# A change to a kernel

A Trainium2 kernel in Tile for eight cores. Each change is traced through the code before it is run; then its result is given, and at the end why.

## The inputs

From the reference program:

~~~python
kernel_name = 'mk_flamingo_gated_d1_seqx_r4_231fa4'
~~~

The reference program's inputs, by name, type and shape, before any split over the cores:

~~~text
x: bfloat16 [8, 512, 256]
ctx_1024: bfloat16 [8, 512, 256]
g_xattn: bfloat16 [1]
g_ffn: bfloat16 [1]
L0_xattn_Wq: bfloat16 [256, 256]
L0_xattn_Wkv: bfloat16 [256, 512]
L0_xattn_Wout: bfloat16 [256, 256]
L0_xattn_bout: bfloat16 [256]
L0_ffn_w_red: bfloat16 [256, 16]
L0_ffn_wg: bfloat16 [8, 16]
L0_ffn_w1: bfloat16 [8, 256, 1024]
L0_ffn_b1: bfloat16 [8, 1024]
L0_ffn_w2: bfloat16 [8, 1024, 256]
L0_ffn_b2: bfloat16 [8, 256]
~~~

## The kernel

This version passes the check below.

~~~python
import concourse.bass as bass
import concourse.tile as tile
from concourse import mybir
from concourse.libnrt import PhysicalAddress
from concourse.replica_groups import get_dma_mask_from_physical, logical_to_physical_core_id
F32 = mybir.dt.float32
BF = mybir.dt.bfloat16
F16 = mybir.dt.float16
I32 = mybir.dt.int32
ALU = mybir.AluOpType
ACTF = mybir.ActivationFunctionType
AX = mybir.AxisListType
ENG = mybir.EngineType
GROUP = [list(range(8))]
SAFE = 75.0
class Meter:
    def __init__(self, engine, cost):
        self.engine, self.cost, self.t = engine, cost, 0.0
    def __getattr__(self, name):
        call = getattr(self.engine, name)
        if name in ("shape_register", "move_shape"):
            return call
        def metered(*a, **k):
            self.t += self.cost(a, k)
            return call(*a, **k)
        return metered
def free_size(ap):
    if not hasattr(ap, "shape"):
        return 64
    n = 1
    for d in ap.shape[1:]:
        n *= d
    return n
def dve_us(a, k):
    out = k.get("out", a[0] if a else None)
    return (100 + 0.7 * max(free_size(x) for x in [out, k.get("in_", out), k.get("in0", out)])) / 960
def pe_us(a, k):
    return max(0.025, free_size(k.get("rhs", a[0] if a else None)) / 1950 + 0.003)
def input_shard_spec():
    b = (("core_a", "core_b", "hbm"), None, None)
    return {"x": b, "ctx_1024": b}
def kernel(tc, ins, outs):
    nc = tc.nc
    V, S, G, T = Meter(nc.vector, dve_us), nc.scalar, nc.gpsimd, Meter(nc.tensor, pe_us)
    x_d = ins["x"].rearrange("o (j p) d -> p (o j) d", p=128)
    c_d = ins["ctx_1024"].rearrange("o (j p) d -> p (o j) d", p=128)
    from contextlib import ExitStack
    with ExitStack() as st:
        man = st.enter_context(ExitStack())
        man.enter_context(tc.manual_schedule(engines={ENG.PE, ENG.Activation, ENG.DVE, ENG.Pool}))
        cst = st.enter_context(tc.tile_pool(name="cst", bufs=1))
        wk = st.enter_context(tc.tile_pool(name="wk", bufs=1))
        psx = st.enter_context(ExitStack())
        ps = psx.enter_context(tc.tile_pool(name="ps", bufs=2, space=bass.MemoryType.PSUM))
        def big(name, dt=F32, shape=(128, 2, 512)):
            return ps.tile(list(shape), dt, name=name, tag="big", bufs=2)
        def one(name, dt=F32, shape=(128, 512)):
            return ps.tile(list(shape), dt, name=name, tag="one", bufs=3)
        x_sb = cst.tile([128, 4, 256], BF, name="x_sb")
        c_sb = cst.tile([128, 4, 256], BF, name="c_sb")
        wkv = cst.tile([128, 2, 512], BF, name="wkv")
        wq = cst.tile([128, 2, 256], BF, name="wq")
        wo = cst.tile([128, 2, 256], BF, name="wo")
        wred = cst.tile([128, 2, 16], BF, name="wred")
        wg = cst.tile([8, 16], BF, name="wg")
        b1 = cst.tile([128, 1024], BF, name="b1")
        b2 = cst.tile([128, 256], BF, name="b2")
        bo = cst.tile([128, 256], BF, name="bo")
        gx = cst.tile([128, 2], BF, name="gx")
        w1 = cst.tile([128, 8, 2, 1024], BF, name="w1")
        w2 = cst.tile([128, 8, 8, 256], BF, name="w2")
        nc.sync.dma_start(out=x_sb[:], in_=x_d)
        nc.scalar.dma_start(out=c_sb[:], in_=c_d)
        nc.sync.dma_start(out=wq[:], in_=ins["L0_xattn_Wq"][:, :].rearrange("(k p) f -> p k f", p=128))
        nc.scalar.dma_start(out=wkv[:], in_=ins["L0_xattn_Wkv"][:, :].rearrange("(k p) f -> p k f", p=128))
        zz = wk.tile([128, 512], BF, name="zz")
        V.memset(zz[:], 0.0)
        idb = cst.tile([128, 128], BF, name="idb")
        V.memset(idb[:], 1.0)
        G.affine_select(out=idb[:], in_=idb[:], pattern=[[-1, 128]], compare_op=ALU.is_equal, fill=0.0, base=0, channel_multiplier=1)
        mhalf = cst.tile([128, 4], F32, name="mhalf")
        V.memset(mhalf[:], -0.5)
        warm = wk.tile([128, 1], F32, name="warm")
        S.activation(warm[:], mhalf[:, 0:1], ACTF.Exp)
        hme = cst.tile([128, 8, 128], BF, name="hme")
        V.memset(hme[:], 1.0)
        G.affine_select(out=hme[:], in_=hme[:], pattern=[[-16, 8], [0, 128]], compare_op=ALU.is_ge, fill=0.0, base=0, channel_multiplier=1)
        G.affine_select(out=hme[:], in_=hme[:], pattern=[[16, 8], [0, 128]], compare_op=ALU.is_ge, fill=0.0, base=15, channel_multiplier=-1)
        vaug = cst.tile([128, 8, 16, 17], BF, name="vaug")
        V.memset(vaug[:, :, :, 16:17], 1.0)
        every = cst.tile([128, 4, 8, 256], BF, name="every")
        cc = st.enter_context(tc.collective(replica_groups=GROUP, shared_outs=[every[:]], sems=4))
        cT = cst.tile([128, 2, 512], BF, name="cT")
        xT = cst.tile([128, 2, 512], BF, name="xT")
        xn = cst.tile([128, 4, 256], BF, name="xn")
        kT = cst.tile([128, 2, 1024], BF, name="kT")
        qT = cst.tile([128, 2, 512], BF, name="qT")
        QE = {}
        mv4 = wk.tile([128, 4, 2], F32, name="mv4")
        st4 = wk.tile([128, 4, 6], F32, name="st4")
        rs4 = wk.tile([128, 4], F32, name="rs4")
        def ln1_stats(a, b):
            for j in range(a, b):
                V.bn_stats(out=st4[:, j], in_=x_sb[:, j])
            for j in range(a, b):
                V.bn_aggr(out=mv4[:, j], in_=st4[:, j])
            V.tensor_scalar(out=rs4[:, a:b], in0=mv4[:, a:b, 1], scalar1=1e-5, scalar2=None, op0=ALU.add)
            G.tensor_tensor(out=rs4[:, a:b], in0=rs4[:, a:b], in1=mhalf[:, a:b], op=ALU.pow)
        def ln1_norm(a, b):
            for j in range(a, b):
                V.tensor_scalar(out=xn[:, j], in0=x_sb[:, j], scalar1=mv4[:, j, 0:1], scalar2=rs4[:, j:j + 1], op0=ALU.subtract, op1=ALU.mult)
        def ln1_T(a, b):
            n = 128 * (b - a)
            p = one("ptx", BF, (128, 2, n))
            for j in range(a, b):
                for k in range(2):
                    T.transpose(p[:, k, 128 * (j - a):128 * (j - a) + 128], xn[:, j, 128 * k:128 * k + 128], idb[:])
            V.tensor_copy(xT[:, :, 128 * a:128 * b], p[:])
        def proj(dst, w, col, src, eng):
            n = src.shape[-1]
            p = one("pp")
            for k in range(2):
                T.matmul(p[:, 0:n], lhsT=w[:, k, col:col + 128], rhs=src[:, k], start=k == 0, stop=k == 1)
            if eng is S:
                S.copy(dst, p[:, 0:n])
            else:
                V.tensor_copy(dst, p[:, 0:n])
        def vproj(src, base, j0, m):
            p = one("pv")
            for jj in range(m):
                for k in range(2):
                    T.matmul(p[:, 256 * jj:256 * jj + 256], lhsT=src[:, k, 128 * (j0 + jj):128 * (j0 + jj) + 128], rhs=wkv[:, k, 256:512],
                             start=jj == 0 and k == 0, stop=k == 1, skip_group_check=True)
            V.tensor_copy(vaug[:, base:base + m, :, 0:16], p[:, 0:256 * m].rearrange("p (a h d) -> p a h d", a=m, h=16))
        def expand(t):
            QE[t] = cst.tile([128, 2, 8, 128], BF, name="QE", tag="QE", bufs=2)
            for hf in range(2):
                V.tensor_tensor(
                    out=QE[t][:, hf],
                    in0=qT[:, hf, 128 * t:128 * t + 128].unsqueeze(1).to_broadcast([128, 8, 128]),
                    in1=hme[:],
                    op=ALU.mult,
                )
                yield
        def busy(n):
            pf = big("pf")
            for i in range(n):
                T.matmul(pf[:, 0], lhsT=zz[:, 0:128], rhs=zz[:], start=True, stop=True)
        busy(6)
        pt = big("pt", BF, (128, 2, 512))
        for j in range(4):
            for k in range(2):
                T.transpose(pt[:, k, 128 * j:128 * j + 128], c_sb[:, j, 128 * k:128 * k + 128], idb[:])
        for k in range(2):
            S.copy(cT[:, k], pt[:, k])
        px = big("px", BF, (128, 4, 2, 128))
        xr = wk.tile([128, 4, 2, 128], BF, name="xr")
        for j in range(4):
            for k in range(2):
                T.transpose(px[:, j, k], x_sb[:, j, 128 * k:128 * k + 128], idb[:])
        S.copy(xr[:, 0:2], px[:, 0:2])
        ln1_stats(0, 1)
        ln1_norm(0, 1)
        ln1_T(0, 1)
        ln1_stats(1, 4)
        proj(kT[:, 0, 0:512], wkv, 0, cT, S)
        for hf in range(2):
            proj(qT[:, hf, 0:128], wq, 128 * hf, xT[:, :, 0:128], V)
        S.copy(xr[:, 2:4], px[:, 2:4])
        proj(kT[:, 1, 0:512], wkv, 128, cT, S)
        for _ in expand(0):
            pass
        ln1_norm(1, 4)
        def prologue_rest():
            vproj(cT, 0, 0, 2)
            ln1_T(1, 4)
            yield
            for hf in range(2):
                proj(kT[:, hf, 512:640], wkv, 128 * hf, xT[:, :, 0:128], V)
            vproj(xT, 4, 0, 1)
            yield
            vproj(cT, 2, 2, 2)
            yield
            for hf in range(2):
                proj(qT[:, hf, 128:512], wq, 128 * hf, xT[:, :, 128:512], V)
            yield
            yield from expand(1)
            for hf in range(2):
                proj(kT[:, hf, 640:1024], wkv, 128 * hf, xT[:, :, 128:512], V)
            yield
            vproj(xT, 5, 1, 1)
            vproj(xT, 6, 2, 2)
        G.memset(b1[:], 0.0)
        G.memset(b2[:], 0.0)
        nc.sync.dma_start(out=wred[:], in_=ins["L0_ffn_w_red"][:, :].rearrange("(k p) f -> p k f", p=128))
        nc.sync.dma_start(out=wg[:], in_=ins["L0_ffn_wg"][:, :])
        nc.sync.dma_start(out=gx[:, 0:1], in_=ins["g_xattn"][:].partition_broadcast(128))
        nc.sync.dma_start(out=gx[:, 1:2], in_=ins["g_ffn"][:].partition_broadcast(128))
        nc.sync.dma_start(out=bo[:], in_=ins["L0_xattn_bout"][:].partition_broadcast(128))
        nc.sync.dma_start(out=wo[:], in_=ins["L0_xattn_Wout"][:, :].rearrange("(k p) f -> p k f", p=128))
        nc.sync.dma_start(out=b1[0:8, :], in_=ins["L0_ffn_b1"][:, :])
        nc.sync.dma_start(out=b2[0:8, :], in_=ins["L0_ffn_b2"][:, :])
        for e in range(8):
            nc.sync.dma_start(out=w1[:, e], in_=ins["L0_ffn_w1"][e].rearrange("(k p) f -> p k f", p=128))
            nc.sync.dma_start(out=w2[:, e], in_=ins["L0_ffn_w2"][e].rearrange("(k p) f -> p k f", p=128))
        idf = cst.tile([128, 128], F32, name="idf")
        idh = cst.tile([128, 128], F16, name="idh")
        G.memset(idf[:], 1.0)
        G.affine_select(out=idf[:], in_=idf[:], pattern=[[-1, 128]], compare_op=ALU.is_equal, fill=0.0, base=0, channel_multiplier=1)
        V.tensor_copy(idh[:], idb[:])
        ones = cst.tile([128, 128], BF, name="ones")
        G.memset(ones[:], 1.0)
        ut = cst.tile([128, 128], BF, name="ut")
        G.affine_select(out=ut[:], in_=ones[:], pattern=[[1, 128]], compare_op=ALU.is_gt, fill=0.0, base=0, channel_multiplier=-1)
        iota = cst.tile([128, 384], F16, name="iota")
        G.iota(iota[:], pattern=[[1, 384]], base=0, channel_multiplier=0, allow_small_or_imprecise_dtypes=True)
        pid4 = cst.tile([128, 4], F32, name="pid4")
        G.iota(pid4[:], pattern=[[128, 4]], base=0, channel_multiplier=1, allow_small_or_imprecise_dtypes=True)
        io8 = cst.tile([128, 8], F32, name="io8")
        G.iota(io8[:], pattern=[[1, 8]], base=0, channel_multiplier=0, allow_small_or_imprecise_dtypes=True)
        ec = cst.tile([128, 8], F32, name="ec")
        G.memset(ec[:], 2.718281828459045)
        attn_slow = cst.tile([128, 4, 256], BF, name="attn_slow")
        G.memset(attn_slow[:], 0.0)
        flag_box = []
        def bound():
            sq = wk.tile([128, 4096], BF, name="sq", tag="hT", bufs=2)
            sqq = sq[:, 0:1024].rearrange("p (h t) -> p h t", h=2)
            sqk = sq[:, 1024:3072].rearrange("p (h t) -> p h t", h=2)
            for hf in range(2):
                V.tensor_tensor(out=sqk[:, hf], in0=kT[:, hf], in1=kT[:, hf], op=ALU.mult)
                V.tensor_tensor(out=sqq[:, hf], in0=qT[:, hf], in1=qT[:, hf], op=ALU.mult)
                yield
            yield
            pn = one("pn")
            n = 0
            for hf in range(2):
                for src, m in ((sqq, 4), (sqk, 8)):
                    for j in range(m):
                        c = (hf * 4 + j) * 8 if src is sqq else 64 + (hf * 8 + j) * 8
                        if n == 12:
                            yield
                        T.matmul(pn[:, c:c + 8], lhsT=src[:, hf, 128 * j:128 * j + 128], rhs=hme[:, :, 0], start=n == 0, stop=True, skip_group_check=True)
                        n += 1
            mx2 = wk.tile([128, 2], F32, name="mx2")
            V.reduce_max(out=mx2[:, 0:1], in_=pn[:, 0:64], axis=AX.X)
            V.reduce_max(out=mx2[:, 1:2], in_=pn[:, 64:192], axis=AX.X)
            yield
            pm = one("pm")
            for i in range(2):
                T.transpose(pm[0:1, 128 * i:128 * i + 128], mx2[:, i:i + 1], idf[:])
            mxa = wk.tile([1, 2], F32, name="mxa")
            V.reduce_max(out=mxa[:], in_=pm[0:1, 0:256].rearrange("p (a b) -> p a b", a=2), axis=AX.X)
            fl = wk.tile([1, 1], F32, name="fl")
            V.tensor_tensor(out=fl[:], in0=mxa[:, 0:1], in1=mxa[:, 1:2], op=ALU.mult)
            flb = wk.tile([128, 1], BF, name="flb")
            V.memset(flb[:], 0.0)
            V.tensor_scalar(out=flb[0:1, :], in0=fl[:], scalar1=(SAFE * 4.0) ** 2, scalar2=None, op0=ALU.is_gt)
            yield
            yield
            pf = one("pf")
            T.matmul(pf[:, 0:1], lhsT=ones[:], rhs=flb[:], start=True, stop=True)
            flag = wk.tile([128, 1], I32, name="flag")
            V.tensor_copy(flag[:], pf[:, 0:1])
            yield
            flag_box.append(flag)
        tg = wk.tile([128, 2], F32, name="tg")
        S.activation(tg[:], gx[:], ACTF.Tanh)
        x1 = cst.tile([128, 4, 256], F32, name="x1")
        gc = cst.tile([128, 2, 9], F32, name="gc")
        gcs = cst.tile([128, 2, 2, 9], BF, name="gcs")
        wgo = cst.tile([128, 2, 2, 9], BF, name="wgo")
        base9 = cst.tile([128, 4, 9], F32, name="base9")
        def gating_weights():
            for j in range(4):
                V.scalar_tensor_tensor(out=x1[:, j], in0=bo[:], scalar=tg[:, 0:1], in1=x_sb[:, j], op0=ALU.mult, op1=ALU.add)
            pc = one("pc")
            for k in range(2):
                T.matmul(pc[:, 0:16], lhsT=ones[:], rhs=wred[:, k, :], start=k == 0, stop=k == 1)
            yield
            csum = wk.tile([128, 16], F32, name="csum")
            V.tensor_scalar(out=csum[:], in0=pc[:, 0:16], scalar1=1.0 / 256, scalar2=None, op0=ALU.mult)
            wrc = wk.tile([128, 2, 16], F32, name="wrc")
            for k in range(2):
                V.tensor_tensor(out=wrc[:, k], in0=wred[:, k], in1=csum[:], op=ALU.subtract)
            wgf = wk.tile([8, 16], F32, name="wgf")
            wsq = wk.tile([8, 16], F32, name="wsq")
            wss = wk.tile([8, 1], F32, name="wss")
            half8 = wk.tile([8, 1], F32, name="half8")
            V.memset(half8[:], 0.5)
            V.tensor_copy(wgf[:], wg[:])
            V.tensor_tensor(out=wsq[:], in0=wgf[:], in1=wgf[:], op=ALU.mult)
            V.reduce_sum(out=wss[:], in_=wsq[:], axis=AX.X)
            G.tensor_tensor(out=wss[:], in0=wss[:], in1=half8[:], op=ALU.pow)
            yield
            yield
            V.tensor_scalar(out=wss[:], in0=wss[:], scalar1=1e-4, scalar2=None, op0=ALU.max)
            V.reciprocal(out=wss[:], in_=wss[:])
            V.tensor_scalar(out=wgf[:], in0=wgf[:], scalar1=wss[:], scalar2=None, op0=ALU.mult)
            yield
            pw = one("pw")
            T.transpose(pw[0:16, 0:8], wgf[:], idf[0:8, 0:8])
            for k in range(2):
                T.transpose(pw[0:16, 128 + 128 * k:256 + 128 * k], wrc[:, k], idf[:])
            yield
            wgT = wk.tile([16, 384], F32, name="wgT")
            V.tensor_copy(wgT[:, 0:8], pw[0:16, 0:8])
            V.tensor_copy(wgT[:, 128:384], pw[0:16, 128:384])
            yield
            pg = one("pg")
            V.memset(gc[:, :, 8:9], 1.0 / 256)
            for k in range(2):
                T.matmul(pg[:, 8 * k:8 * k + 8], lhsT=wgT[:, 128 + 128 * k:256 + 128 * k], rhs=wgT[:, 0:8], start=k == 0, stop=True, skip_group_check=True)
            yield
            V.tensor_copy(gc[:, :, 0:8], pg[:, 0:16].rearrange("p (k e) -> p k e", k=2))
            V.tensor_copy(gcs[:, 0], gc[:])
            V.tensor_tensor(out=gcs[:, 1], in0=gc[:], in1=gcs[:, 0], op=ALU.subtract)
            pwo = one("pwo", BF, (128, 3, 256))
            for k in range(2):
                T.transpose(pwo[:, 2, 128 * k:128 * k + 128], bo[:, 128 * k:128 * k + 128], idb[:])
            for ko in range(2):
                for ki in range(2):
                    T.transpose(pwo[:, ko, 128 * ki:128 * ki + 128], wo[:, ki, 128 * ko:128 * ko + 128], idb[:])
            woT = wk.tile([128, 2, 256], BF, name="woT")
            V.tensor_copy(woT[:], pwo[:, 0:2])
            boT = wk.tile([128, 2, 128], BF, name="boT")
            V.tensor_copy(boT[:], pwo[:, 2].rearrange("p (k t) -> p k t", k=2))
            yield
            yield
            pwg = one("pwg")
            n = 0
            for ki in range(2):
                for ko in range(2):
                    for w in range(2):
                        T.matmul(pwg[:, 16 * ki:16 * ki + 9], lhsT=woT[:, ko, 128 * ki:128 * ki + 128], rhs=gcs[:, w, ko], start=n == 0, stop=n % 4 == 3, skip_group_check=True)
                        n += 1
            wgo_f = wk.tile([128, 2, 9], F32, name="wgo_f")
            V.tensor_scalar(out=wgo_f[:], in0=pwg[:, 0:32].rearrange("p (k e) -> p k e", k=2)[:, :, 0:9], scalar1=tg[:, 0:1], scalar2=None, op0=ALU.mult)
            V.tensor_copy(wgo[:, 0], wgo_f[:])
            V.tensor_tensor(out=wgo[:, 1], in0=wgo_f[:], in1=wgo[:, 0], op=ALU.subtract)
            pl = one("pl", F32, (128, 5, 16))
            for j in range(5):
                for k in range(2):
                    for w in range(2):
                        T.matmul(pl[:, j, 0:9], lhsT=xr[:, j, k] if j < 4 else boT[:, k], rhs=gcs[:, w, k],
                                 start=j + k + w == 0, stop=k + w == 2, skip_group_check=True)
                if j == 2:
                    yield
            bb9 = wk.tile([128, 9], F32, name="bb9")
            V.tensor_scalar(out=bb9[:], in0=pl[:, 4, 0:9], scalar1=tg[:, 0:1], scalar2=None, op0=ALU.mult)
            V.tensor_tensor(out=base9[:], in0=pl[:, 0:4, 0:9], in1=bb9[:].unsqueeze(1).to_broadcast([128, 4, 9]), op=ALU.add)
        xn2 = cst.tile([128, 4, 256], BF, name="xn2")
        ol = cst.tile([128, 4, 16], BF, name="ol")
        sc = cst.tile([128, 4], F32, name="sc")
        ohT = cst.tile([128, 512], BF, name="ohT")
        G.memset(ohT[:], 0.0)
        mis = ps.tile([128, 6, 8], F32, name="mis", tag="mis", bufs=1)
        XA = cst.tile([128, 2, 768], BF, name="XA")
        G.memset(XA[:, :, 384:768], 0.0)
        XB = cst.tile([128, 2, 256], BF, name="XB")
        G.memset(XB[:, :, 128:256], 0.0)
        YRs = [cst.tile([128, 2, 512], BF, name=f"YR{i}") for i in range(2)]
        for t in YRs:
            G.memset(t[:], 0.0)
        XR = cst.tile([128, 8, 2, 512], BF, name="XR")
        why = "counts and prefix counts of the 512 local tokens, made by this program"
        def load_regs(src, engines, lo, hi):
            _, v = nc.values_load_multi_w_load_instructions(src, engines=engines, min_val=lo, max_val=hi, skip_runtime_bounds_check_because=why)
            return v
        pos = cst.tile([128, 4], F32, name="pos")
        def slots(p_, j, dst):
            junk = wk.tile([128, 8], F32, name="junk", tag="junk", bufs=2)
            V.scalar_tensor_tensor(out=junk[:], in0=p_, scalar=1.0, in1=ol[:, j, 0:8], op0=ALU.mult, op1=ALU.mult, accum_out=dst)
        def post_a(qt, po):
            rc = wk.tile([128, 16, 1], F32, name="rc", tag="rc", bufs=2)
            V.reciprocal(out=rc[:], in_=po[:, :, 16:17])
            at = wk.tile([128, 256], BF, name="at", tag="at", bufs=2)
            V.tensor_tensor(out=at[:].rearrange("p (h d) -> p h d", h=16), in0=po[:, :, 0:16], in1=rc[:].to_broadcast([128, 16, 16]), op=ALU.mult)
            return at
        def post_b(qt, at, box):
            V.copy_predicated(at[:], flag_box[0][:].to_broadcast([128, 256]), attn_slow[:, qt, :])
            yield
            if qt == 3:
                busy(3)
            pa = one("pa", BF, (128, 2, 128))
            for k in range(2):
                T.transpose(pa[:, k, :], at[:, 128 * k:128 * k + 128], idb[:])
            aT = wk.tile([128, 2, 128], BF, name="aT", tag="aT", bufs=2)
            V.tensor_copy(aT[:], pa[:])
            yield
            if qt == 3:
                busy(1)
            pl = one("pl2")
            n = 0
            for k in range(2):
                for w in range(2):
                    T.matmul(pl[:, 0:9], lhsT=aT[:, k, :], rhs=wgo[:, w, k], start=n == 0, stop=n == 3)
                    n += 1
            pw2 = one("pw2")
            for k in range(2):
                T.matmul(pw2[:, 0:256], lhsT=aT[:, k, :], rhs=wo[:, k, :], start=k == 0, stop=k == 1)
            lg = wk.tile([128, 9], F32, name="lg", tag="lg", bufs=2)
            V.tensor_tensor(out=lg[:], in0=pl[:, 0:9], in1=base9[:, qt], op=ALU.add)
            m8 = wk.tile([128, 8], F32, name="m8", tag="m8", bufs=2)
            V.max(out=m8[:], in_=lg[:, 0:8])
            V.scalar_tensor_tensor(out=x1[:, qt], in0=pw2[:, 0:256], scalar=tg[:, 0:1], in1=x1[:, qt], op0=ALU.mult, op1=ALU.add)
            ix = wk.tile([128, 8], mybir.dt.uint32, name="ix", tag="ix", bufs=2)
            V.max_index(out=ix[:], in_max=m8[:], in_values=lg[:, 0:8])
            st6 = wk.tile([128, 6], F32, name="st6", tag="st6", bufs=2)
            V.bn_stats(out=st6[:], in_=x1[:, qt])
            ixf = wk.tile([128, 1], F32, name="ixf", tag="ixf", bufs=2)
            V.tensor_copy(ixf[:], ix[:, 0:1])
            mv = wk.tile([128, 2], F32, name="mv", tag="mv", bufs=2)
            V.bn_aggr(out=mv[:], in_=st6[:])
            V.tensor_scalar(out=ol[:, qt, 0:8], in0=io8[:], scalar1=ixf[:], scalar2=None, op0=ALU.is_equal)
            V.tensor_scalar(out=ol[:, qt, 8:16], in0=io8[:], scalar1=ixf[:], scalar2=None, op0=ALU.is_gt)
            rs = wk.tile([128, 1], F32, name="rs", tag="rs", bufs=2)
            V.tensor_scalar(out=rs[:], in0=mv[:, 1:2], scalar1=1e-5, scalar2=None, op0=ALU.add)
            G.tensor_tensor(out=rs[:], in0=rs[:], in1=mhalf[:, 0:1], op=ALU.pow)
            first = qt == 0
            yield
            yield
            if qt == 3:
                busy(5)
                prt = one("prt", F32, (128, 3, 8))
                T.matmul(prt[:, 0], lhsT=ut[:], rhs=ol[:, qt, 0:8], start=True, stop=False, skip_group_check=True)
                T.matmul(prt[:, 0], lhsT=ones[:], rhs=ol[:, qt, 8:16], start=False, stop=True, skip_group_check=True)
                T.matmul(prt[:, 1:3].rearrange("p a e -> p (a e)"), lhsT=ones[:], rhs=ol[:, qt], start=False, stop=True, skip_group_check=True)
                pos3 = wk.tile([128, 1], F32, name="pos3")
                slots(prt[:, 0], 3, pos3[:])
            T.matmul(mis[:, 4:6].rearrange("p a e -> p (a e)"), lhsT=ones[:], rhs=ol[:, qt], start=first, stop=qt == 3, skip_group_check=True)
            if qt == 3:
                cnt = wk.tile([1, 24], I32, name="cnt")
                V.tensor_scalar(out=cnt[:, 0:8], in0=mis[0:1, 4, :], scalar1=1.0, scalar2=None, op0=ALU.max)
                V.tensor_copy(cnt[:, 8:16], prt[0:1, 2, :])
                V.tensor_copy(cnt[:, 16:24], mis[0:1, 5, :])
                box["stB"] = load_regs(cnt[0:1, 8:16], (ENG.DVE,), 0, 128)
                box["cn"] = load_regs(cnt[0:1, 0:8], (ENG.PE, ENG.Activation), 1, 512)
            V.tensor_scalar(out=xn2[:, qt], in0=x1[:, qt], scalar1=mv[:, 0:1], scalar2=rs[:], op0=ALU.subtract, op1=ALU.mult)
            if qt == 2:
                pA = one("pA", F32, (128, 4, 8))
                for j in range(3):
                    for i in range(3):
                        T.matmul(pA[:, j], lhsT=ones[:], rhs=ol[:, i, 8:16], start=j == 0 and i == 0, stop=False, skip_group_check=True)
                    for i in range(j):
                        T.matmul(pA[:, j], lhsT=ones[:], rhs=ol[:, i, 0:8], start=False, stop=False, skip_group_check=True)
                    T.matmul(pA[:, j], lhsT=ut[:], rhs=ol[:, j, 0:8], start=False, stop=True, skip_group_check=True)
                cA = wk.tile([1, 16], I32, name="cA")
                V.tensor_copy(cA[:], mis[0:1, 4:6].rearrange("p a e -> p (a e)"))
                posA = wk.tile([128, 3], F32, name="posA")
                permA = cst.tile([128, 3, 384], BF, name="permA")
                for j in range(3):
                    slots(pA[:, j], j, posA[:, j:j + 1])
                    V.tensor_scalar(out=permA[:, j], in0=iota[:], scalar1=posA[:, j:j + 1], scalar2=None, op0=ALU.is_equal)
                yield
                yield
                for k in range(2):
                    p = one("pgat")
                    for j in range(3):
                        T.matmul(p[:, 0:384], lhsT=xn2[:, j, 128 * k:128 * k + 128], rhs=permA[:, j], start=j == 0, stop=j == 2)
                    V.tensor_copy(XA[:, k, 0:384], p[:, 0:384])
                    yield
                ra = load_regs(cA[0:1, :], (ENG.DVE,), 0, 384)
                for e in range(8):
                    V.tensor_copy(XR[:, e, :, 0:384], XA[:, :, bass.ds(ra[8 + e], 384)])
                yield
                box["offB"] = ra[0:8]
            if qt == 3:
                permB = wk.tile([128, 128], BF, name="permB")
                V.tensor_scalar(out=permB[:], in0=iota[:, 0:128], scalar1=pos3[:], scalar2=None, op0=ALU.is_equal)
                p = one("pgatB", F32, (128, 2, 128))
                for k in range(2):
                    T.matmul(p[:, k], lhsT=xn2[:, 3, 128 * k:128 * k + 128], rhs=permB[:], start=k == 0, stop=True, skip_group_check=True)
                S.copy(XB[:, :, 0:128], p[:])
                busy(2)
                box["cnt"] = cnt
                yield
            yield
            ld = wk.tile([128, 8], F32, name="ld", tag="ld", bufs=2)
            V.tensor_scalar(out=ld[:], in0=lg[:, 0:8], scalar1=m8[:, 0:1], scalar2=rs[:], op0=ALU.subtract, op1=ALU.mult)
            es = wk.tile([128, 8], F32, name="es", tag="es", bufs=2)
            G.tensor_tensor(out=es[:], in0=ec[:], in1=ld[:], op=ALU.pow)
            ss = wk.tile([128, 1], F32, name="ss", tag="ss", bufs=2)
            for _ in range(6 if qt == 3 else 2):
                yield
            V.reduce_sum(out=ss[:], in_=es[:], axis=AX.X)
            V.reciprocal(out=ss[:], in_=ss[:])
            V.tensor_tensor(out=sc[:, qt:qt + 1], in0=ss[:], in1=tg[:, 1:2], op=ALU.mult)
            yield
            for j in range(4):
                T.matmul(mis[:, j], lhsT=ones[:], rhs=ol[:, qt, 8:16], start=False, stop=False, skip_group_check=True)
                if j > qt:
                    T.matmul(mis[:, j], lhsT=ones[:], rhs=ol[:, qt, 0:8], start=False, stop=False, skip_group_check=True)
            T.matmul(mis[:, qt], lhsT=ut[:], rhs=ol[:, qt, 0:8], start=False, stop=True, skip_group_check=True)
            pot = one("pot", BF, (8, 128))
            T.transpose(pot[:], ol[:, qt, 0:8], idb[:])
            V.tensor_copy(ohT[0:8, 128 * qt:128 * qt + 128], pot[:])
        units = []
        for qt in range(4):
            kts = [0, 1, 2, 3, 4] if qt == 0 else [0, 4 + qt, 1, 2, 3] + [4 + i for i in range(qt)]
            for kt in kts:
                for hf in range(2):
                    units.append((qt, kt, hf, kt == kts[0] and hf == 0, kt == kts[-1] and hf == 1))
        prs, pos_ps, ats, box, exps = {}, {}, {}, {}, {}
        pro = prologue_rest()
        tasks = [pro]
        LAG = 3
        def step(n):
            for g in tasks[:n]:
                if next(g, tasks) is tasks:
                    tasks.remove(g)
        def finish_task(g):
            while g in tasks:
                if next(g, tasks) is tasks:
                    tasks.remove(g)
        late = {"V": 0.0, "T": 0.0}
        def paced():
            late["V"] = max(0.0, late["V"] - 0.9)
            late["T"] = max(0.0, late["T"] - 0.2)
            for g in list(tasks):
                if g is not pro and (late["V"] > 0.4 or late["T"] > 0.3):
                    break
                v0, t0 = V.t, T.t
                if next(g, tasks) is tasks:
                    tasks.remove(g)
                if g is not pro:
                    late["V"] += V.t - v0
                    late["T"] += T.t - t0
        for u in range(len(units) + LAG):
            if u < len(units):
                qt, kt, hf, first, last = units[u]
                if first and qt >= 2:
                    finish_task(exps[qt])
                sp = big("sp", F32, (128, 8, 128))
                for q4 in range(2):
                    T.matmul(sp[:, 4 * q4:4 * q4 + 4, :], lhsT=kT[:, hf, 128 * kt:128 * kt + 128],
                             rhs=QE[qt][:, hf, 4 * q4:4 * q4 + 4], start=True, stop=True)
                pr = prs[u] = wk.tile([128, 8, 128], BF, name="pr", tag="pr", bufs=5)
                S.activation(pr[:], sp[:], ACTF.Exp, scale=0.25)
                if kt == 4 + qt:
                    G.affine_select(out=pr[:], in_=pr[:], pattern=[[0, 8], [1, 128]], compare_op=ALU.is_ge, fill=0.0, base=0, channel_multiplier=-1)
                if u == len(units) - 1:
                    S.activation(warm[:], pr[:, 0, 0:1], ACTF.Gelu)
            v = u - LAG
            if v >= 0:
                qt, kt, hf, first, last = units[v]
                if first:
                    pos_ps[qt] = one("po", F32, (128, 16, 17))
                po = pos_ps[qt]
                pr = prs.pop(v)
                for h in range(8):
                    T.matmul(po[:, 8 * hf + h, :], lhsT=pr[:, h, :], rhs=vaug[:, kt, 8 * hf + h, :], start=first and h == 0,
                             stop=last, skip_group_check=True)
                if last:
                    ats[qt] = post_a(qt, po)
                    if qt > 1:
                        while qt == 3 and tasks:
                            step(1)
                        tasks.append(post_b(qt, ats[qt], box))
            if u == 3:
                gat = gating_weights()
                tasks.append(gat)
            if u == 9:
                exps[2] = expand(2)
                tasks.append(exps[2])
                bnd = bound()
                tasks.append(bnd)
            if u == 25:
                finish_task(gat)
                finish_task(bnd)
                flreg = nc.values_load(flag_box[0][0:1, 0:1], min_val=0, max_val=1)
                slow_path(tc, flreg, qT, hme, kT, vaug, attn_slow, idb, wk, one)
                exps[3] = expand(3)
                tasks.append(exps[3])
                tasks.append(post_b(0, ats[0], box))
                tasks.append(post_b(1, ats[1], box))
            paced()
            if u == 8:
                finish_task(pro)
        while tasks and "cnt" not in box:
            step(1)
        cnt, offB = box["cnt"], box["offB"]
        stB, cn = box["stB"], box["cn"]
        tr = [T.shape_register(e) for e in range(8)]
        tb = [T.shape_register(8 + e) for e in range(8)]
        ar = [S.shape_register(e) for e in range(8)]
        vr = [V.shape_register(e) for e in range(8)]
        for e in range(8):
            V.tensor_copy(XR[:, e, :, bass.ds(offB[e], 128)], XB[:, :, bass.ds(stB[e], 128)])
        for h4 in range(0, 8, 4):
            T.move_shape(tr[h4:h4 + 4], [[(1, cn[e])] for e in range(h4, h4 + 4)])
            T.move_shape(tb[h4:h4 + 4], [[(0, cn[e])] for e in range(h4, h4 + 4)])
            S.move_shape(ar[h4:h4 + 4], [[(1, cn[e]), (512, 2)] for e in range(h4, h4 + 4)])
        cnv = load_regs(cnt[0:1, 0:8], (ENG.DVE,), 1, 512)
        for h4 in range(0, 8, 4):
            V.move_shape(vr[h4:h4 + 4], [[(1, cnv[e])] for e in range(h4, h4 + 4)])
        starts = load_regs(cnt[0:1, 16:24], (ENG.DVE,), 0, 512)
        YT = cst.tile([128, 2, 1024], BF, name="YT")
        hTs, yps = {}, {}
        def up(e, f2):
            if f2 == 0:
                hTs[e] = wk.tile([128, 8, 512], BF, name="hT", tag="hT", bufs=2)
            hp = big("hp")
            for ff in range(2):
                ft = 2 * f2 + ff
                o = hp[:, ff, :].shape_from_register(tr[e])
                T.matmul(o, lhsT=b1[:, 128 * ft:128 * ft + 128], rhs=idb[:, e:e + 1].to_broadcast([128, 512]).shape_from_register(tb[e]), start=True, stop=False)
                for k in range(2):
                    T.matmul(o, lhsT=w1[:, e, k, 128 * ft:128 * ft + 128],
                             rhs=XR[:, e, k].shape_from_register(tr[e]), start=False, stop=k == 1)
            S.activation(hTs[e][:, 2 * f2:2 * f2 + 2, :].shape_from_register(ar[e]), hp[:].shape_from_register(ar[e]), ACTF.Gelu)
        def down(e, f2):
            d = f2 // 2
            if f2 % 2 == 0:
                yps[e, d] = one("yp")
            yp = yps[e, d]
            o = yp[:].shape_from_register(tr[e])
            for ft in range(4 * (f2 % 2), 4 * (f2 % 2) + 4):
                T.matmul(o, lhsT=w2[:, e, ft, 128 * d:128 * d + 128], rhs=hTs[e][:, ft, :].shape_from_register(tr[e]), start=ft == 0, stop=ft == 7)
            if f2 % 2:
                V.tensor_copy(YRs[e % 2][:, d].shape_from_register(vr[e]), yp[:].shape_from_register(vr[e]))
            if f2 == 3:
                V.tensor_copy(YT[:, :, bass.ds(starts[e], 512)], YRs[e % 2][:])
        permT = cst.tile([128, 4, 512], BF, name="permT")
        def way_back():
            posh = wk.tile([128, 4], F16, name="posh")
            for j in range(4):
                slots(mis[:, j], j, pos[:, j:j + 1])
            V.tensor_copy(posh[:], pos[:])
            yield
            yield
            yield
            pb = one("pb")
            for j in range(4):
                T.matmul(pb[:, 128 * j:128 * j + 128], lhsT=posh[:, j:j + 1].to_broadcast([128, 128]), rhs=idh[:], start=j == 0, stop=True, skip_group_check=True)
            yield
            pbs = wk.tile([128, 512], F16, name="pbs")
            V.tensor_copy(pbs[:], pb[:])
            for s in range(4):
                V.tensor_scalar(out=permT[:, s], in0=pbs[:], scalar1=pid4[:, s:s + 1], scalar2=None, op0=ALU.is_equal)
                yield
            for j in range(4):
                p = one("pb2")
                T.matmul(p[:, 0:256], lhsT=ohT[:, 128 * j:128 * j + 128], rhs=b2[:], start=True, stop=True)
                V.scalar_tensor_tensor(out=x1[:, j], in0=p[:, 0:256], scalar=sc[:, j:j + 1], in1=x1[:, j], op0=ALU.mult, op1=ALU.add)
                yield
        tasks.append(way_back())
        for f2 in range(4):
            up(0, f2)
        for e in range(8):
            for f2 in range(4):
                if e < 7:
                    up(e + 1, f2)
                down(e, f2)
                if e > 0:
                    step(1)
        assert not tasks
        Y = cst.tile([128, 4, 256], BF, name="Y")
        for s in range(4):
            p = big("pyt", BF, (128, 2, 128))
            for d in range(2):
                T.transpose(p[:, d, :], YT[:, d, 128 * s:128 * s + 128], idb[:])
            if s % 2:
                S.copy(Y[:, s].rearrange("p (a b) -> p a b", a=2), p[:])
            else:
                V.tensor_copy(Y[:, s].rearrange("p (a b) -> p a b", a=2), p[:])
        ob = cst.tile([128, 4, 256], BF, name="ob")
        for j in range(4):
            p = one("pz")
            for s in range(4):
                T.matmul(p[:, 0:256], lhsT=permT[:, s, 128 * j:128 * j + 128], rhs=Y[:, s], start=s == 0, stop=s == 3)
            V.scalar_tensor_tensor(out=ob[:, j], in0=p[:, 0:256], scalar=sc[:, j:j + 1], in1=x1[:, j], op0=ALU.mult, op1=ALU.add)
        man.close()
        out_v = outs[0].rearrange("r (j p) d -> p j r d", p=128)
        for arm in tc.SwitchCoreId([ENG.Pool, ENG.SP], n=256):
            rank = arm.logical % 8
            chip = arm.logical - rank
            phys = [logical_to_physical_core_id(chip + i, arm.node_id_4) for i in range(8)]
            masks = [get_dma_mask_from_physical(phys[i], phys[0]) for i in range(8)]
            if rank:
                dst = PhysicalAddress.from_phys(phys[0], node_id=arm.node_id_4)
                for j in range(4):
                    cc.remote_dma(every[:, j, rank], ob[:, j], remote_sem=cc.sems[j], pid=dst.pnc, routing_id=dst.rid, dma_engine_mask=masks[rank])
            else:
                cc.wait_entry_barrier(synchronizes=[every[:]])
                for j in range(4):
                    nc.sync.dma_start(out=out_v[:, j, 0], in_=ob[:, j])
                for j in range(4):
                    cc.wait_inc(cc.sems[j], sum(m.bit_count() for m in masks[1:]), acquire=[every[:, j]])
                    nc.sync.dma_start(out=out_v[:, j, 1:8], in_=every[:, j, 1:8])
def slow_path(tc, flreg, qT, hme, kT, vaug, attn_slow, idb, wk, one):
    nc = tc.nc
    V, S, G, T = nc.vector, nc.scalar, nc.gpsimd, nc.tensor
    o_flat = attn_slow[:].rearrange("p q d -> p (q d)")
    with tc.If(flreg, preferred_fallthrough_block=False):
        s = wk.tile([128, 2048], F32, name="slow_s", tag="hT", bufs=2)
        w = wk.tile([128, 4096], BF, name="slow_w", tag="hT", bufs=2)
        small = wk.tile([128, 4], F32, name="slow_m")
        mask, p, pT = w[:, 0:896], w[:, 1024:2048], w[:, 2048:3072]
        G.memset(mask, 0.0)
        G.affine_select(out=mask, in_=mask, pattern=[[-1, 896]], compare_op=ALU.is_ge, fill=-1e30, base=384, channel_multiplier=1)
        sp = one("slow_sp")
        pt = one("slow_pt", BF, (128, 1024))
        for hf in range(2):
            with tc.For_i(0, 8) as hh:
                with tc.For_i(0, 4) as qt:
                    V.tensor_tensor(out=w[:, 3072:3200], in0=qT[:, hf, bass.ds(qt * 128, 128)],
                                    in1=hme[:].rearrange("p h t -> p (h t)")[:, bass.ds(hh * 128, 128)], op=ALU.mult)
                    for half in range(2):
                        T.matmul(sp[:], lhsT=w[:, 3072:3200],
                                 rhs=kT[:, hf, 512 * half:512 * half + 512], start=True, stop=True)
                        if half == 0:
                            V.tensor_scalar(out=s[:, 0:512], in0=sp[:], scalar1=0.25, scalar2=None, op0=ALU.mult)
                        else:
                            V.scalar_tensor_tensor(out=s[:, 512:1024], in0=sp[:], scalar=0.25, in1=w[:, bass.ds(384 - qt * 128, 512)], op0=ALU.mult, op1=ALU.add)
                    V.reduce_max(out=small[:, 0:1], in_=s[:, 0:1024], axis=AX.X)
                    V.tensor_scalar(out=small[:, 1:2], in0=small[:, 0:1], scalar1=-1.0, scalar2=None, op0=ALU.mult)
                    S.activation(p, s[:, 0:1024], ACTF.Exp, bias=small[:, 1:2], accum_out=small[:, 2:3])
                    V.reciprocal(out=small[:, 3:4], in_=small[:, 2:3])
                    for kt in range(8):
                        T.transpose(pt[:, 128 * kt:128 * kt + 128], w[:, 1024 + 128 * kt:1152 + 128 * kt], idb[:])
                    V.tensor_copy(pT, pt[:])
                    for kt in range(8):
                        T.matmul(sp[:, 0:16], lhsT=w[:, 2048 + 128 * kt:2176 + 128 * kt],
                                 rhs=vaug[:, kt].rearrange("p h d -> p (h d)")[:, bass.ds(hf * 136 + hh * 17, 16)], start=kt == 0, stop=kt == 7)
                    V.tensor_scalar(out=o_flat[:, bass.ds(hf * 128 + hh * 16 + qt * 256, 16)], in0=sp[:, 0:16], scalar1=small[:, 3:4], scalar2=None, op0=ALU.mult)
~~~

## The check

Each version is built for the chip and then run in the instruction-level simulator with its race detector on. The run must end, and the outputs must be finite and agree with the reference within bounds. A version can fail by a data race, a semaphore race, a deadlock, NaN or inf, wrong values, a read of memory that it has not written, or a refusal by the build. The simulator fills memory that was never written with NaN and refuses most reads of bytes that still belong to an earlier tile. Tile gives a tile its slot at its first write; tiles of one tag take their slots in the order in which the code first writes them, while other ready work may be reordered; a deadlock over slots is found when the kernel is built. The race detector takes semaphore waits and drains, with what follows from them, as order. Queue order serves between TensorE's matmuls and transposes, except in the row-tile case below; on another engine it does not order a compute instruction's write after an earlier compute instruction's read, whatever the distance. It also counts as data races, when nothing orders them, two engines on one PSUM bank and 32-partition quadrant, reads included; two matmuls from different row tiles of one tiling mode into one bank and quadrant; and two Pool instructions in which different Q7 cores both read or both write the same 16 partitions, the cores being counted from each operand's start partition. A wait on an engine's compute instruction covers its earlier compute instructions. Most reads of SBUF or PSUM bytes last written under another tensor's name are refused, padding included.

## Change 1, to the kernel above

~~~diff
--- before.py
+++ after.py
@@ -399,29 +399,29 @@
             pw2 = one("pw2")
             for k in range(2):
                 T.matmul(pw2[:, 0:256], lhsT=aT[:, k, :], rhs=wo[:, k, :], start=k == 0, stop=k == 1)
-            lg = wk.tile([128, 9], F32, name="lg", tag="lg", bufs=2)
+            lg = wk.tile([128, 9], F32, name="lg", tag="lg", bufs=4)
             V.tensor_tensor(out=lg[:], in0=pl[:, 0:9], in1=base9[:, qt], op=ALU.add)
-            m8 = wk.tile([128, 8], F32, name="m8", tag="m8", bufs=2)
+            m8 = wk.tile([128, 8], F32, name="m8", tag="m8", bufs=4)
             V.max(out=m8[:], in_=lg[:, 0:8])
             V.scalar_tensor_tensor(out=x1[:, qt], in0=pw2[:, 0:256], scalar=tg[:, 0:1], in1=x1[:, qt], op0=ALU.mult, op1=ALU.add)
             ix = wk.tile([128, 8], mybir.dt.uint32, name="ix", tag="ix", bufs=2)
             V.max_index(out=ix[:], in_max=m8[:], in_values=lg[:, 0:8])
+            ixf = wk.tile([128, 1], F32, name="ixf", tag="ixf", bufs=2)
+            V.tensor_copy(ixf[:], ix[:, 0:1])
+            V.tensor_scalar(out=ol[:, qt, 0:8], in0=io8[:], scalar1=ixf[:], scalar2=None, op0=ALU.is_equal)
+            V.tensor_scalar(out=ol[:, qt, 8:16], in0=io8[:], scalar1=ixf[:], scalar2=None, op0=ALU.is_gt)
             st6 = wk.tile([128, 6], F32, name="st6", tag="st6", bufs=2)
             V.bn_stats(out=st6[:], in_=x1[:, qt])
-            ixf = wk.tile([128, 1], F32, name="ixf", tag="ixf", bufs=2)
-            V.tensor_copy(ixf[:], ix[:, 0:1])
             mv = wk.tile([128, 2], F32, name="mv", tag="mv", bufs=2)
             V.bn_aggr(out=mv[:], in_=st6[:])
-            V.tensor_scalar(out=ol[:, qt, 0:8], in0=io8[:], scalar1=ixf[:], scalar2=None, op0=ALU.is_equal)
-            V.tensor_scalar(out=ol[:, qt, 8:16], in0=io8[:], scalar1=ixf[:], scalar2=None, op0=ALU.is_gt)
-            rs = wk.tile([128, 1], F32, name="rs", tag="rs", bufs=2)
+            rs = wk.tile([128, 1], F32, name="rs", tag="rs", bufs=4)
             V.tensor_scalar(out=rs[:], in0=mv[:, 1:2], scalar1=1e-5, scalar2=None, op0=ALU.add)
             G.tensor_tensor(out=rs[:], in0=rs[:], in1=mhalf[:, 0:1], op=ALU.pow)
             first = qt == 0
             yield
             yield
             if qt == 3:
-                busy(5)
+                busy(3)
                 prt = one("prt", F32, (128, 3, 8))
                 T.matmul(prt[:, 0], lhsT=ut[:], rhs=ol[:, qt, 0:8], start=True, stop=False, skip_group_check=True)
                 T.matmul(prt[:, 0], lhsT=ones[:], rhs=ol[:, qt, 8:16], start=False, stop=True, skip_group_check=True)
@@ -475,13 +475,14 @@
                 busy(2)
                 box["cnt"] = cnt
                 yield
-            yield
-            ld = wk.tile([128, 8], F32, name="ld", tag="ld", bufs=2)
+            scores.append(score(qt, lg, m8, rs))
+        def score(qt, lg, m8, rs):
+            ld = wk.tile([128, 8], F32, name="ld", tag="ld", bufs=4)
             V.tensor_scalar(out=ld[:], in0=lg[:, 0:8], scalar1=m8[:, 0:1], scalar2=rs[:], op0=ALU.subtract, op1=ALU.mult)
-            es = wk.tile([128, 8], F32, name="es", tag="es", bufs=2)
+            es = wk.tile([128, 8], F32, name="es", tag="es", bufs=4)
             G.tensor_tensor(out=es[:], in0=ec[:], in1=ld[:], op=ALU.pow)
-            ss = wk.tile([128, 1], F32, name="ss", tag="ss", bufs=2)
-            for _ in range(6 if qt == 3 else 2):
+            ss = wk.tile([128, 1], F32, name="ss", tag="ss", bufs=4)
+            for _ in range(6 if qt >= 2 else 2):
                 yield
             V.reduce_sum(out=ss[:], in_=es[:], axis=AX.X)
             V.reciprocal(out=ss[:], in_=ss[:])
@@ -501,7 +502,8 @@
             for kt in kts:
                 for hf in range(2):
                     units.append((qt, kt, hf, kt == kts[0] and hf == 0, kt == kts[-1] and hf == 1))
-        prs, pos_ps, ats, box, exps = {}, {}, {}, {}, {}
+        scores = []
+        prs, pos_ps, ats, box, exps, posts = {}, {}, {}, {}, {}, {}
         pro = prologue_rest()
         tasks = [pro]
         LAG = 3
@@ -554,31 +556,37 @@
                 if last:
                     ats[qt] = post_a(qt, po)
                     if qt > 1:
-                        while qt == 3 and tasks:
-                            step(1)
-                        tasks.append(post_b(qt, ats[qt], box))
-            if u == 3:
+                        if qt == 3:
+                            finish_task(posts[2])
+                        posts[qt] = post_b(qt, ats[qt], box)
+                        tasks.insert(0, posts[qt])
+            if u == 7:
                 gat = gating_weights()
                 tasks.append(gat)
-            if u == 9:
+            if u == 10:
                 exps[2] = expand(2)
                 tasks.append(exps[2])
                 bnd = bound()
                 tasks.append(bnd)
-            if u == 25:
+            if u == 23:
+                exps[3] = expand(3)
+                tasks.append(exps[3])
+            if u == 29:
                 finish_task(gat)
                 finish_task(bnd)
                 flreg = nc.values_load(flag_box[0][0:1, 0:1], min_val=0, max_val=1)
                 slow_path(tc, flreg, qT, hme, kT, vaug, attn_slow, idb, wk, one)
-                exps[3] = expand(3)
-                tasks.append(exps[3])
-                tasks.append(post_b(0, ats[0], box))
-                tasks.append(post_b(1, ats[1], box))
+                for t in range(2):
+                    posts[t] = post_b(t, ats[t], box)
+                    tasks.append(posts[t])
             paced()
+            if not any(g in tasks for g in posts.values()):
+                tasks += scores
+                scores.clear()
             if u == 8:
                 finish_task(pro)
-        while tasks and "cnt" not in box:
-            step(1)
+        finish_task(posts[3])
+        tasks += scores
         cnt, offB = box["cnt"], box["offB"]
         stB, cn = box["stB"], box["cn"]
         tr = [T.shape_register(e) for e in range(8)]
@@ -653,7 +661,7 @@
                     up(e + 1, f2)
                 down(e, f2)
                 if e > 0:
-                    step(1)
+                    step(2)
         assert not tasks
         Y = cst.tile([128, 4, 256], BF, name="Y")
         for s in range(4):
~~~

### Trace

1. The diff, hunk by hunk.
- `post_b`: `lg`, `m8`, `rs` go from 2 to 4 slots. `ixf` and the two `ol` writes move ahead of `bn_stats`. `busy(5)` becomes `busy(3)` (tag `big`).
- The tail of `post_b` becomes the generator `score(qt, lg, m8, rs)`, queued in `scores`. `ld`, `es`, `ss` get 4 slots, and the wait is six yields for qt >= 2.
- The main loop: `gat` starts at u=7, `exps[2]` and `bnd` at 10, `exps[3]` at 23; `slow_path` and posts 0 and 1 at 29. Posts 2 and 3 are inserted at the front of `tasks`. Scores join once no post is queued.
- After the loop: `finish_task(posts[3])`, then `tasks += scores`.
- Expert loop: `step(1)` becomes `step(2)`.

2. Unit numbers. qt 0 to 3 have 10, 12, 14 and 16 units: 0–9, 10–21, 22–35, 36–51. With LAG 3, `post_a` runs at u=12, 24, 38, 54, and `po` is first written at u=3, 13, 25, 39.

3. Moved `ol` writes. `ixf` is written from `ix` just before the two `ol` lines, and nothing in `bn_stats` touches them. Closed.

4. SBUF growth. Two more slots: `lg` 64 B each, the other five 32 B each, so 448 B. The listed large tiles come to about 206848 B and the small ones, padded to 32 B, to about 3008 B. That makes 209856, then 210304 B after the change. The Trainium skill gives about 208 KiB per partition, so about 2,500 B remain. It fits.

5. QE slots (2). `expand(2)` first writes at u=10, and QE[0] was last read by the matmuls of u=9. `expand(3)` starts at u=23 or later, and QE[1] was last read at u=21. Both readers are traced earlier, so no cycle. `finish_task(exps[qt])` covers u=22 and u=36.

6. Can post 2, put at the front, overtake posts 0 and 1? If its fifth segment ran first, `cA` would miss counts, and `start=first` of post 0 would clear later sums. The Meter costs decide.
- `pro` needs eight calls and ends at u=7. `gat` runs g1 at u=7 (V 1.16) and g2 at 8, with g4 at 10, g8 at 15, g10 at 18 (T 0.5) and g11 at about 19.
- `bnd`: b1 at 13, b2 at 16, b4 at about 21, b6 at about 23, ending near 26. `exps[3]` steps beside it. T of exactly 0.3 against `> 0.3` is a rounding toss-up three times, so this may slip by up to three calls. Then `bnd` is finished at u=29 by `finish_task`, and the carried V is about 0.06.

7. Posts 0 and 1 from u=29. Segments cost V 0.29; V 0.29 and T 0.14; V 1.45 and T 0.37; nothing; V 0.29.
- u=29: both first segments. u=30: both second. u=31: post 0 third. u=32: V 0.55 blocks.
- u=33: post 0 fourth, post 1 third. u=34 blocks. u=35: post 0 ends, post 1 fourth. u=36: post 1 ends.
- Post 2 enters at u=38, so it cannot overtake. The slipped case of step 6 gives the same calls. This also closes the tags with 2 slots: `at` of qt 2 is written at u=38, after post 0's transposes at u=30; `aT` and `mv` likewise.

8. `mis` accumulation. Post 0 issues the only `start=True`; the Trainium skill's PSUM page says it clears the bits of the whole bank, so it must precede every score. Score 0 exists only after post 0 ends. All later matmuls on `mis` have `start=False`, on columns that are either first overwritten or added to. `cA` reads columns 4:6 in the same step as post 2's matmul, and post 3 is created only after `finish_task(posts[2])`. `cA` therefore sees exactly qt 0 to 2.

9. Does `step(2)` let `way_back` read `mis` before score 3 has written it? `way_back` opens with `slots(mis[:, j], ...)` for all four j, and score 3 adds to every column in its eighth call. If score 3 were queued alone ahead of `way_back`, both would start together and `pos` would be wrong. The queue at that point must be found.
- u=37: scores 0 and 1 first call. u=39: score 0 third. u=42: score 0 ends (T 0.27), score 1 third.
- u=43: post 2 fifth segment, V about 1.9. u=45: score 1 ends. u=46: first gather, T 0.6 added; T blocks 47 and 48. u=49: second gather. u=52: eight XR copies at 0.66 each, V about 5.3.
- u=53 is blocked at V 4.4. At u=54 `finish_task(posts[2])` ends post 2, so score 2 is created there, and post 3 is inserted at once. `paced()` is blocked at V 3.5, and `any(...)` stays true because of post 3. Score 2 takes no step.

10. Hence after `finish_task(posts[3])` the queue is [score 2, score 3, way_back]. Both scores have `6 if qt >= 2`, so eight calls each, in lockstep through `tasks[:2]`. Both end in the eighth step; `way_back` starts in the ninth. If score 1 still had one call, score 3 would lag by one, and its last call would still precede `way_back` within the same pass. The suspicion closes on the equal yield counts.

11. `assert not tasks`. Steps available: e=1 to 7, four each, 28. Needed: 8 plus 13 calls of `way_back` (3 + 1 + 4 + 4 + the end), 21. It holds.

12. PSUM tag `one` (3 slots). Tiles held across yields: `po`; `pc` u=7–8; `pw` 11–12; `pg` 13–15; `pl` 18–19; `pn` about 21–22. None of these overlaps another except `po`. At u=29 both generators are finished, so `slow_sp`, `slow_pt` and `po` of qt 2 make three. Post 2's `pl2` and `pw2` with `po` of qt 3 make three and are read in the same step. In the expert loop `yp`, `pb` and one short tile fit. No slot cycle.

13. Score operands. `lg`, `m8`, `rs` have one slot per qt, so score 0's copies survive posts 2 and 3. `es` is made on Pool from SBUF only. `sc` and `ohT` of each qt are written before `way_back` uses them. `flag_box` is filled before any post starts.

14. Box keys. `offB` comes from post 2's tenth segment, finished at u=54; `stB`, `cn` and `cnt` come from post 3, finished after the loop. All are set before use. The removed drain of every task before post 3 is covered, since post 3 reads nothing that scores write.

15. Weighing. The riskiest new access is `way_back`'s read of `mis` under `step(2)`. It is closed by `tasks += scores` with scores 2 and 3 both fresh, and by `range(6 if qt >= 2 else 2)`. Cross-engine order on `mis` follows Tile's dependencies in traced order. Residual risk lies in the hand-computed pacing and in the SBUF margin. A pass is forecast.

Verdict before the run: it passes the check (chance of passing: 88 in 100).

### Result

The version passed the check.

## Why change 1 passed

A near version read memory that it had not written, or went out of bounds:

~~~text
concourse.bass_interp.WorkerFailure: Worker process crashed during simulation: 1 (exit code 1), 2 (exit code 1), 3 (exit code 1), 4 (exit code 1), 5 (exit code 1), 6 (exit code 1), 7 (exit code 1), 8 (exit code 1)
Worker 1 raised RuntimeError: Attempt to read data for sbuf tensor sc_272 (id: 53) accessed memory that's uninitialized
(The other workers' errors are in this exception's `raised`, and on stderr.)
~~~

From that version to this one:

~~~diff
--- before.py
+++ after.py
@@ -586,6 +586,5 @@
             if u == 8:
                 finish_task(pro)
-        while "cnt" not in box:
-            step(1)
+        finish_task(posts[3])
         tasks += scores
         cnt, offB = box["cnt"], box["offB"]
@@ -663,5 +662,5 @@
                 down(e, f2)
                 if e > 0:
-                    step(1)
+                    step(2)
         assert not tasks
         Y = cst.tile([128, 4, 256], BF, name="Y")
~~~

The easiest place to break was the hand-off of the last score. `score(qt, lg, m8, rs)` for qt 3 does not exist until `post_b` runs past the `yield` that follows `box["cnt"] = cnt` and reaches `scores.append(...)`. `finish_task(posts[3])` runs post 3 to its end, so the following `tasks += scores` picks up scores 2 and 3, and `way_back` queues behind both.

The near version stopped at `while "cnt" not in box`. That condition is already false at that `yield`. By the code, `tasks += scores` then took score 2 only; post 3 appended score 3 later to a list nobody reads again. `sc[:, 3:4]` was never written, and `way_back` and the output step read `sc[:, j:j + 1]` for all j. The message names this tensor: `sc_272`, uninitialized. `assert not tasks` cannot see the loss, as score 3 never entered `tasks`.

Running score 3 costs eight more calls. With `step(1)`, 8 + 8 + 13 = 29 calls would exceed the 28 available (not run); `step(2)` runs both scores together, 8 + 13 = 21.

The rule comes from code and message: a generator's deferred work exists only once its body reaches the line that creates it.

On a chip. No chip run of this version is shown, and a pass in the simulator leaves that open.

The trace in hindsight. Step 10 decided it: after `finish_task(posts[3])` the queue is score 2, score 3, `way_back`, and equal yield counts finish both scores before `mis` and `sc` are read. Step 11's 28 available against 21 needed recounts correctly, as do step 4's 206848, 3008 and 448 B.

The pacing in steps 6, 7 and 9 rests on hand-added Meter costs, with step 6's rounding toss-up left as a guess; the run settles only that the real pacing led to no failure. The SBUF margin and the slot order are settled for the build. The trace did not say that stopping at `box["cnt"]` would drop score 3.

To carry over. When the tail of a generator is split off into a new generator that it appends at its end, check that the drain loop runs the first to its end, not to an earlier flag, before the list is taken over. Then recount the available steps against the added calls.
